# A change to a kernel

A Trainium2 kernel in raw Bass. Each change is traced through the code before it is run; then its result is given, and at the end why.

## The inputs

From the reference program:

~~~python
kernel_name = 'mk_adaln_attn_ffn_d1_seqx_r8_4a5e8a'
~~~

The reference program's inputs, by name, type and shape:

~~~text
x: float32 [32, 32, 256]
cond_2048: float32 [32, 256]
L0_cond_W_ih: float32 [256, 768]
L0_cond_W_hh: float32 [256, 768]
L0_cond_b_ih: float32 [768]
L0_cond_b_hh: float32 [768]
L0_attn_W_delta: float32 [256, 128]
L0_attn_W_dt: float32 [128, 256]
L0_attn_b_dt: float32 [256]
L0_attn_W_B: float32 [256, 16]
L0_attn_W_C: float32 [256, 16]
L0_attn_A_log: float32 [256, 16]
L0_attn_D: float32 [256]
L0_cond2_W_emb: float32 [256, 512]
L0_cond2_b_emb: float32 [512]
L0_cond2_g_norm: float32 [256]
L0_cond2_W_qkv: float32 [256, 768]
L0_cond2_g_q: float32 [16]
L0_cond2_g_k: float32 [16]
L0_cond2_W_out: float32 [256, 256]
L0_ffn_w1: float32 [1024, 256]
L0_ffn_b1: float32 [1024]
L0_ffn_ln_g: float32 [1024]
L0_ffn_ln_b: float32 [1024]
L0_ffn_w2: float32 [256, 1024]
L0_ffn_b2: float32 [256]
~~~

## The kernel

This version passes the check below. Parts that the changes do not touch are left out, as marked.

~~~python
from contextlib import ExitStack
import concourse.bass as bass
from concourse import mybir
F32 = mybir.dt.float32
BF16 = mybir.dt.bfloat16
ALU = mybir.AluOpType
ACT = mybir.ActivationFunctionType
AX = mybir.AxisListType
P = 128
B = 32
T = 32
D = 256
Q = D // P
N = 16
R = 128
TC = 4
NBLK = T // TC
STEP = Q * B
BLK = TC * STEP
W = STEP * N
PAD = TC
HEADS = 16
DH = D // HEADS
F = 1024
FK = F // P
TILES = B * T // P
MAGIC = 1.5 * 2.0 ** 23
EPS_Q, EPS_F = 1e-6, 1e-5
LEAST = 1e-5
def count(i, per, more):
    return i * per + more
def build(nc, t_in, out):
    with ExitStack() as ctx:
        def sb(name, shape, dt=F32):
            return ctx.enter_context(nc.sbuf_tensor(name, shape, dt))
        def pb(name, shape, dt=F32):
            return ctx.enter_context(nc.psum_tensor(name, shape, dt))
        def sem(name):
            return ctx.enter_context(nc.semaphore(name))
        xT = sb("xT", [P, Q, T * B])
        w_ih = sb("w_ih", [P, Q, 3 * D])
        w_hh = sb("w_hh", [P, Q, 4, 3 * STEP])
        w_delta = sb("w_delta", [P, Q, R])
        w_bc = sb("w_bc", [P, Q, 4 * 2 * N])
# ... lines 45 to 50 left out
        mean_ones = sb("mean_ones", [P, P])
        ident_b = sb("ident_b", [P, P], BF16)
        w1i = sb("w1i", [P, Q, F], BF16)
        w2i = sb("w2i", [P, FK, D], BF16)
# ... lines 55 to 98 left out
        banks = pb("banks", [P, 8, 512])
# ... lines 100 to 108 left out
        rstd = r1[:, 2048:3072]
        v_tok = decay[:].rearrange("p k q n c -> p (k q n c)").rearrange("p (i c) -> p i c", i=TILES)
        h_act = r1.rearrange("p (i c) -> p i c", i=TILES)
        r2 = read[:].rearrange("p k t q n c -> p (k t q n c)")
        k_split = r2[:, 0:4096].rearrange("p (q e c) -> p q e c", q=Q, e=2)
        qT = r2[:, 4096:6144].rearrange("p (q c) -> p q c", q=Q)
        xn = r2[:, 6144:8192].rearrange("p (q c) -> p q c", q=Q)
        oT = r2[:, 1024:1536].rearrange("p (k q c) -> p k q c", k=2, q=Q)
        pT = r2[:, 6144:8192].rearrange("p (k c) -> p k c", k=4)
        r3 = fed[:].rearrange("p t q n c -> p (t q n c)")
        rs = r3[:, 0:2048].rearrange("p (q c) -> p q c", q=Q)
        e_all = r3.rearrange("p (i c) -> p i c", i=TILES)
        z_tok = steps[:].rearrange("p k t q c -> p (k t q c)").rearrange("p (i c) -> p i c", i=TILES)
        unused = r2[:, 0:F]
        y_int = r3[:, 0:2048].bitcast(BF16).rearrange("p (k c) -> p k c", k=4)
        yiT = r3[:, 2048:4096].bitcast(BF16).rearrange("p (k j c) -> p k j c", k=4, j=FK)
        res = giT[:].rearrange("p k c -> p (k c)").rearrange("p (i c) -> p i c", i=TILES)
        outs = r2[:, 6144:8192].rearrange("p (i c) -> p i c", i=TILES)
        xiT = w_hh[:].rearrange("p q j c -> p (q j c)")[:, 0:T * B].bitcast(BF16).rearrange("p (q c) -> p q c", q=Q)
        r4 = state[:].rearrange("p k q n c -> p (k q n c)")
        x_rnd = r4.rearrange("p (i c) -> p i c", i=TILES)
        x_int = w_ih[:].rearrange("p q c -> p (q c)")[:, 0:T * B].bitcast(BF16).rearrange("p (i c) -> p i c", i=TILES)
        mx = sb("mx", [P, TILES, HEADS])
        den = sb("den", [P, TILES, HEADS])
        st = sb("st", [P, 8, TILES])
        bn = sb("bn", [P, TILES, 2, 6])
        mv = sb("mv", [P, TILES, 2])
        st2 = sb("st2", [P, 8, TILES])
        half_m = sb("half_m", [P, TILES])
        loaded = sem("loaded")
        loaded_x = sem("loaded_x")
        loaded_xr = sem("loaded_xr")
        rates_ready = sem("rates_ready")
        steps_ready = sem("steps_ready")
        bc_ready = sem("bc_ready")
        zeroed = sem("zeroed")
        read_pool = sem("read_pool")
# ... lines 146 to 216 left out
        oT_ready = sem("oT_ready")
        z_psum = sem("z_psum")
        zc_ready = sem("zc_ready")
        zsq_ready = sem("zsq_ready")
        zmx_ready = sem("zmx_ready")
# ... lines 222 to 224 left out
        xr1 = sem("xr1")
        xr2 = sem("xr2")
        xt_psum = sem("xt_psum")
        xt_ready = sem("xt_ready")
        h_psum = sem("h_psum")
        hb_ready = sem("hb_ready")
        silu_ready = sem("silu_ready")
        gelu_ready = sem("gelu_ready")
# ... lines 233 to 257 left out
        LOADS_X = [(w_ih, "w_ih"), (cols, "cols")]
        LOADS = [(h_init, "h_init"), (ident, "ident"), (b_hn, "b_hn"), (w_hh, "w_hh"),
                 (w_delta, "w_delta"), (w_bc, "w_bc"), (w_dt, "w_dt"), (a_log, "a_log"), (eye, "eye")]
        LOADS_B = [(w_emb, "w_emb"), (mean_ones, "mean_ones"), (w_out, "w_out"),
                   (w_qkv, "w_qkv"), (head_ones, "head_ones")]
        PROJ = [(g, c0, cn) for c0, cn in ((0, 2 * TC * B), (256, 384), (640, 384)) for g in range(6)]
        AHEAD = 6
        PROJ_BANKS = ys + spare
        SUM_FROM = (0, 0, 3, 8, N)
        def projections(i, s):
            return range(AHEAD + 2 * s, AHEAD + 2 * s + 2) if i == 0 else range(AHEAD + 8 + s, AHEAD + 9 + s)
        DVE_TILES = ((0, 1), (4, 5))
        POOL_TILES = ((2, 3), (6, 7))
        HALF = TILES // 2
        def values_bank(i):
            return 4 * (i % 2) if i < HALF else 0
        def z_bank(i):
            return 4 * (i % 2) if i < HALF else 4
        def wait_normed(engine, i):
            half, n = i // 4, i % 2
            engine.wait_ge(yd_ready if i in DVE_TILES[half] else yp_ready, 2 * half + n + 1)
        @block.sync
        def _(sp):
            sp.dma_start(xT[:, :, 0:256], t_in["xT"][:, :, 0:256]).then_inc(loaded_x, 16)
            for tile, name in LOADS_X:
                sp.dma_start(tile[:], t_in[name]).then_inc(loaded_x, 16)
            for tile, name in LOADS:
                sp.dma_start(tile[:], t_in[name]).then_inc(loaded, 16)
            sp.dma_start(xT[:, :, 256:], t_in["xT"][:, :, 256:]).then_inc(loaded_xr, 16)
            sp.dma_start(w_raw, t_in["w12"]).then_inc(loaded_w, 16)
            for tile, name in LOADS_B:
                sp.dma_start(tile[:], t_in[name]).then_inc(loaded_b, 16)
            for tile, name in ((b1_all, "b1"), (ln_g_all, "ln_g"), (ln_b_all, "ln_b"), (b2_all, "b2")):
                sp.dma_start(tile[:], t_in[name].broadcast_to(list(tile.shape))).then_inc(loaded_b, 16)
            for i in range(TILES):
                sp.wait_ge(out_ready, i + 1)
                sp.dma_start(out[i * P:(i + 1) * P, :], outs[:, i, :]).then_inc(stored, 16)
            sp.wait_ge(stored, 16 * TILES)
        B_IH, B_HH, B_DT, D_SKIP, B_EMB, G_NORM, G_Q, G_K, EVEN = 0, 6, 12, 14, 16, 20, 22, 23, 24
        ALL_B = 16 * (len(LOADS_B) + 4)
        @block.tensor
        def _(pe):
            def project(k):
                g, c0, cn = PROJ[k]
                bank = PROJ_BANKS[k % 4]
                if k == AHEAD:
                    pe.wait_ge(loaded_xr, 16)
                if k >= 4:
                    pe.wait_ge(gi_sb, k - 3)
                for q in range(Q):
                    mm = pe.matmul(bank[:, 0:cn], w_ih[:, q, g * P:(g + 1) * P], xT[:, q, c0:c0 + cn],
                                   start=(q == 0), stop=(q == Q - 1))
                mm.then_inc(gi_psum, 1)
# ... lines 311 to 315 left out
            def gru(i, par, s):
                bank = gates[s % 2]
                if isinstance(i, int) and i == 0 and s == 0:
                    pe.wait_ge(gi_g, AHEAD)
                pe.matmul(bank[:, 0:3 * STEP], ident[:],
                          gi[:, bass.ds(i * TC + s, 1), 0:3 * STEP].rearrange("p o c -> p (o c)"),
                          start=True, stop=False)
                pe.wait_ge(h_ready, count(i, TC, s + 1))
                prev = hs[:, 1 - par, TC - 1] if s == 0 else hs[:, par, s - 1]
                for q in range(Q):
                    for j in range(4):
                        mm = pe.matmul(bank[32 * j:32 * j + 32, 0:3 * STEP], prev[:, q, :], w_hh[:, q, j, :],
                                       start=False, stop=(q == Q - 1))
                mm.then_inc(gates_ready, 1)
            def low_rank(i, par):
                bank = prep[1 - par]
                for q in range(Q):
                    pe.matmul(bank[:, 0:TC * 2 * N], w_bc[:, q, :], hs[:, 1 - par, :, q, :],
                              start=(q == 0), stop=(q == Q - 1))
                for q in range(Q):
                    mm = pe.matmul(bank[:, 384:512], w_delta[:, q, :], hs[:, 1 - par, :, q, :],
                                   start=(q == 0), stop=(q == Q - 1))
                mm.then_inc(low_psum, 1)
            def step_size(i, par):
                bank = prep[1 - par]
                pe.wait_ge(low_ready, count(i, 1, 0))
                pe.wait_ge(bc_ready, count(i, 1, 0))
                for q in range(Q):
                    mm = pe.matmul(bank[:, 128:384].rearrange("p (t q b) -> p t q b", t=TC, q=Q)[:, :, q, :],
                                   w_dt[:, q * P:(q + 1) * P], low[:], start=True, stop=True)
                mm.then_inc(v_psum, 1)
            def sum_states(i, par, s):
                bank = ys[1 - par]
                if s == 1:
                    pe.wait_ge(read_ready, count(i, 1, -1))
                    pe.wait_ge(read_pool, count(i, 3, -3))
                for n in range(SUM_FROM[s], SUM_FROM[s + 1]):
                    mm = pe.matmul(bank[:, 0:BLK], ident[:],
                                   read[:, 1 - par, :, :, n, :].rearrange("p t q c -> p (t q) c"),
                                   start=(n == 0), stop=(n == N - 1))
                if s == TC - 1:
                    mm.then_inc(y_done, 1)
            def decay_rates(i, par, s):
                if s == 0:
                    pe.wait_ge(steps_ready, count(i, 4, -4))
                for q in range(Q):
                    pe.wait_ge(decay_ready, count(i, Q * TC, Q * s + q + 1 - 2 * Q * TC))
                    pe.matmul(spare[q][:], steps[:, par, s, q, :], rates[:, q].rearrange("p n c -> p (n c)"),
                              start=True, stop=True).then_inc(da_ready, 1)
            def modulation():
                pe.wait_ge(loaded_b, ALL_B)
                for c in range(2 * Q):
                    for q in range(Q):
                        pe.matmul(prep[1][:, c * B:(c + 1) * B], w_emb[:, q, c * P:(c + 1) * P], h_init[:, q, :],
                                  start=(q == 0), stop=(q == Q - 1))
                pe.wait_ge(wsum_ready, 4)
                for half in range(2):
                    mm = pe.matmul(prep[1][:, 4 * B:4 * B + 2], mean_ones[:], w_sum[:, half], start=(half == 0),
                                   stop=(half == 1))
                mm.then_inc(emb_psum, 1)
            def body(i, par, do_gru, do_prep, do_big, do_y):
                for s in range(TC):
                    if do_gru:
                        gru(i, par, s)
                    if isinstance(i, int) and i < 2:
                        for k in projections(i, s):
                            project(k)
                        if i == 1 and s == 0:
                            modulation()
                    if do_big and s == 0:
                        decay_rates(i, par, 0)
                    if s == 0 and do_prep:
                        if not do_gru:
                            pe.wait_ge(h_ready, T + 1)
                        low_rank(i, par)
                    if do_big and s + 1 < TC:
                        decay_rates(i, par, s + 1)
                    if s == 1 and do_prep:
                        step_size(i, par)
                    if do_y and s > 0:
                        sum_states(i, par, s)
            body(0, 0, True, False, False, False)
# ... lines 398 to 412 left out
            for i in range(TILES):
                for q in range(Q):
                    at = (i % 2) * D + q * P
                    mm = pe.transpose(banks[:, 4 + i // 2, at:at + P], x2[:, q, i * P:(i + 1) * P], ident[:])
                mm.then_inc(rt_psum, 1)
            pe.wait_ge(xn_ready, Q)
# ... lines 419 to 443 left out
            def logits(i):
                if i == 0:
                    pe.wait_ge(qk_ready, 6)
                elif i == 1:
                    pe.wait_ge(v_ready, TILES)
                else:
                    pe.wait_ge(sub_ready, i - 1)
                for half in range(Q):
# ... lines 452 to 458 left out
            def values(i):
                if i == 0:
                    pe.wait_ge(sub_ready, TILES)
                if 2 <= i <= HALF:
                    pe.wait_ge(zc_ready, i - 1)
                if i == HALF:
                    pe.wait_ge(oT_ready, HALF)
                if i > HALF:
                    pe.wait_ge(oT_ready, i)
                pe.wait_ge(pT_ready, i + 1)
                p_of = pT[:, i % 4].rearrange("p (g h c) -> p g h c", g=4, h=Q)
                for half in range(Q):
                    for r in range(4):
                        for g in range(4):
                            f = half * P + 32 * g
                            mm = pe.matmul(banks[32 * g:32 * g + 32, values_bank(i) + r, 64 * half:64 * half + 64],
                                           v_tok[32 * r:32 * r + 32, i, f:f + 32],
                                           p_of[32 * r:32 * r + 32, g, half, :], start=True, stop=True)
                mm.then_inc(pv_psum, 1)
            def project_out(i):
                pe.wait_ge(oT_ready, i + 1)
                for q in range(Q):
                    mm = pe.matmul(banks[:, z_bank(i), 256:512], oT[:, i % 2, q, :], w_out[:, q, :],
                                   start=(q == 0), stop=(q == Q - 1))
                mm.then_inc(z_psum, 1)
            def turn_x(i):
                if i % HALF == 0:
                    pe.wait_ge(xr2, i // HALF + 1)
                if i >= 1:
                    pe.wait_ge(xt_ready, i)
                if i == 0:
                    pe.wait_ge(oT_ready, HALF)
                at = banks[:, 5, 0:P].bitcast(BF16)
                for q in range(Q):
                    mm = pe.transpose(at[:, q * P:(q + 1) * P], x_int[:, i, q * P:(q + 1) * P], ident_b[:])
                mm.then_inc(xt_psum, 1)
            def first_layer(i):
                pe.wait_ge(xt_ready, i + 1)
                if i >= 1:
                    pe.wait_ge(hb_ready, i)
                for n in range(2):
                    for q in range(Q):
                        mm = pe.matmul(banks[:, 6 + n], xiT[:, q, i * P:(i + 1) * P],
                                       w1i[:, q, n * 512:(n + 1) * 512], start=(q == 0), stop=(q == Q - 1))
                mm.then_inc(h_psum, 1)
            for i in range(TILES):
                logits(i)
            for i in range(TILES):
                values(i)
                if i >= 1:
                    project_out(i - 1)
                if i >= HALF:
                    turn_x(i - HALF)
                    first_layer(i - HALF)
            project_out(TILES - 1)
            for i in range(HALF, TILES):
                turn_x(i)
            for i in range(HALF, TILES):
                first_layer(i)
            def turn_h(i):
                pe.wait_ge(yq2, i + 1)
                if i >= 2:
                    pe.wait_ge(yt_ready, i - 1)
                at = banks[:, i % 2].bitcast(BF16)
                for j in range(FK):
                    mm = pe.transpose(at[:, j * P:(j + 1) * P], y_int[:, i % 4, j * P:(j + 1) * P], ident_b[:])
                mm.then_inc(yt_psum, 1)
            def second_layer(i):
                pe.wait_ge(yt_ready, i + 1)
                if i >= 2:
                    pe.wait_ge(out_ready, i - 1)
                for j in range(FK):
                    mm = pe.matmul(banks[:, 2 + i % 2, 0:D], yiT[:, i % 4, j, :], w2i[:, j, :],
                                   start=(j == 0), stop=(j == FK - 1))
                mm.then_inc(o_psum, 1)
# ... lines 534 to 539 left out
        def _(act):
            def project(k):
                g, c0, cn = PROJ[k]
                act.wait_ge(gi_psum, k + 1)
                if k >= 4:
                    act.wait_ge(gi_g, k - 3)
                act.activation(giT[:, k % 4, 0:cn], PROJ_BANKS[k % 4][:, 0:cn], ACT.Identity,
                               bias=b_rzn[:, g:g + 1]).then_inc(gi_sb, 1)
# ... lines 548 to 553 left out
            def weight_sum(k):
                w, half = k // 2, k % 2
                if k == 0:
                    act.wait_ge(loaded_w, 16)
                else:
                    act.wait_ge(wsum_ready, k)
                act.activation(unused_abs, w_raw[:, w, half * 1024:(half + 1) * 1024], ACT.Abs,
                               accum_out=w_sum[:, half, w:w + 1]).then_inc(wsum_ready, 1)
            def gru_rz(i, s):
                act.wait_ge(gates_ready, count(i, TC, s + 1))
                act.activation(rz[:], gates[s % 2][:, 0:4 * B], ACT.Tanh, scale=0.5).then_inc(rz_ready, 1)
            def gru_n(i, s):
                act.wait_ge(npre_ready, count(i, TC, s + 1))
                act.activation(n_gate[:], n_pre[:], ACT.Tanh).then_inc(n_ready, 1)
            def exp_decay(i, s):
                for q in range(Q):
                    act.wait_ge(da_ready, count(i, Q * TC, Q * s + q + 1 - 2 * Q * TC))
                    if q == 0:
                        act.wait_ge(kept_ready, count(i, TC, s + 1 - 2 * TC))
                    act.activation(decay[:, s % 2, q].rearrange("p n c -> p (n c)"), spare[q][:], ACT.Exp,
                                   scale=-1.0).then_inc(decay_ready, 1)
            def copy_low(i, par):
                act.wait_ge(low_psum, count(i, 1, 0))
                act.activation(low[:], prep[1 - par][:, 384:512], ACT.Copy).then_inc(low_ready, 1)
                for q in range(Q):
                    to = x2T[:, q, :, bass.ds(i * TC + (PAD - TC), TC)].rearrange("p b t -> p t b")
                    act.activation(to, hs[:, 1 - par, :, q, :], ACT.Copy,
                                   scale=cols[:, D_SKIP + q:D_SKIP + q + 1]).then_inc(dh_ready, 1)
            def soft_exp(i, par):
                act.wait_ge(v_psum, count(i, 1, 0))
                for q in range(Q):
                    act.activation(sp_e[:, :, q, :],
                                   prep[1 - par][:, 128:384].rearrange("p (t q b) -> p t q b", t=TC, q=Q)[:, :, q, :],
                                   ACT.Exp, bias=cols[:, B_DT + q:B_DT + q + 1]).then_inc(spe_ready, 1)
            def soft_log(i, par):
                act.wait_ge(spm_ready, count(i, 1, 0))
                act.activation(sp_l[:], sp_e[:], ACT.Ln, bias=1.0).then_inc(spl_ready, 1)
            def spread_steps(i, par):
                act.wait_ge(delta_ready, count(i, 2, 0))
                if isinstance(i, int) and i == 1:
                    act.wait_ge(zeroed, 2)
                for j in range(4):
                    act.activation(steps[32 * j:32 * j + 32, 1 - par, :, :, 32 * j:32 * j + 32].rearrange("p t q b -> p (t q) b"),
                                   deltaT[32 * j:32 * j + 32].rearrange("p t q b -> p (t q) b"), ACT.Copy).then_inc(steps_ready, 1)
            def body(i, par, do_gru, do_prep, do_big):
                for s in range(TC):
                    if do_gru:
                        gru_rz(i, s)
                        gru_n(i, s)
                    if isinstance(i, int) and i < 2:
                        for k in projections(i, s):
                            project(k)
                    if isinstance(i, int) and i == 0 and s >= 2:
                        weight_sum(2 * s - 4)
                        weight_sum(2 * s - 3)
                    if do_big and s == 0:
                        exp_decay(i, 0)
                    if do_prep and s == 0:
                        copy_low(i, par)
                    if do_big and s + 1 < TC:
                        exp_decay(i, s + 1)
                    if do_prep and s == 1:
                        soft_exp(i, par)
                    if do_prep and s == 2:
                        soft_log(i, par)
                    if do_prep and s == 3:
                        spread_steps(i, par)
            body(0, 0, True, False, False)
# ... lines 622 to 651 left out
            for i in range(TILES):
                act.wait_ge(sub_ready, i + 1)
                act.activation(e_all[:, i], e_all[:, i], ACT.Exp).then_inc(exp_ready, 1)
            def even_heads(i):
                act.wait_ge(pv_psum, i + 1)
                o_of = banks[:, values_bank(i):values_bank(i) + 4, 0:128].rearrange("p r (h e c) -> p h e r c", h=Q, e=2)
                if i >= 2:
                    act.wait_ge(z_psum, i - 1)
                for half in range(Q):
                    act.activation(oT[:, i % 2, half].rearrange("p (r c) -> p r c", r=4), o_of[:, half, 0], ACT.Copy,
                                   scale=cols[:, EVEN:EVEN + 1]).then_inc(oe_ready, 1)
            def take_z(i):
                act.wait_ge(z_psum, i + 1)
                act.activation(z_tok[:, i], banks[:, z_bank(i), 256:512], ACT.Copy).then_inc(zc_ready, 1)
                act.wait_ge(zc_ready, i + 1)
                if i >= 1:
                    act.wait_ge(zsq_ready, i)
                act.activation(unused[:, 0:D], z_tok[:, i], ACT.Square, accum_out=st[:, 0, i:i + 1]).then_inc(zsq_ready, 1)
            def copy_x(i):
                act.wait_ge(xt_psum, i + 1)
                act.activation(xiT[:, :, i * P:(i + 1) * P], banks[:, 5, 0:P].bitcast(BF16).rearrange("p (q c) -> p q c", q=Q),
                               ACT.Copy).then_inc(xt_ready, 1)
            def silu(i):
                act.wait_ge(hb_ready, i + 1)
                act.activation(h_act[:, i], h_act[:, i], ACT.Silu).then_inc(silu_ready, 1)
            def gelu(i):
                act.wait_ge(silu_ready, i + 1)
                act.activation(h_act[:, i], h_act[:, i], ACT.Gelu).then_inc(gelu_ready, 1)
            for i in range(TILES):
                even_heads(i)
                if i >= 1:
                    take_z(i - 1)
                if i >= HALF:
                    copy_x(i - HALF)
                    if i > HALF:
                        silu(i - HALF - 1)
            take_z(TILES - 1)
            silu(HALF - 1)
            for i in range(HALF):
                gelu(i)
                copy_x(HALF + i)
            for i in range(HALF, TILES):
                silu(i)
            for i in range(HALF, TILES):
                gelu(i)
            def square(pair):
                for i in (2 * pair, 2 * pair + 1):
                    wait_normed(act, i)
                    if i >= 1:
                        act.wait_ge(ysq_ready, i)
                    act.activation(unused, h_act[:, i], ACT.Square, accum_out=st2[:, 3, i:i + 1]).then_inc(ysq_ready, 1)
            def scale_round(pair):
                act.wait_ge(ysc_ready, pair + 1)
                act.wait_ge(ymx_ready, 2 * pair + 2)
                for i in (2 * pair, 2 * pair + 1):
                    act.activation(h_act[:, i], h_act[:, i], ACT.Identity, scale=st2[:, 7, i:i + 1],
                                   bias=MAGIC).then_inc(yr_ready, 1)
            def copy_turned(pair):
                for i in (2 * pair, 2 * pair + 1):
                    act.wait_ge(yt_psum, i + 1)
                    act.activation(yiT[:, i % 4].rearrange("p j c -> p (j c)"), banks[:, i % 2].bitcast(BF16), ACT.Copy).then_inc(yt_ready, 1)
# ... lines 713 to 717 left out
        def _(dve):
# ... lines 719 to 721 left out
            def project(k):
                g, c0, cn = PROJ[k]
                dve.wait_ge(gi_sb, k + 1)
                at = (g if g < 4 else g + 2) * B
                dve.transpose(gi[:, c0 // B:(c0 + cn) // B, at:at + B],
                              giT[:, k % 4, 0:cn].rearrange("p (t b) -> p t b", b=B)).then_inc(gi_g, 1)
            dve.wait_ge(loaded, 16 * len(LOADS))
# ... lines 729 to 733 left out
            def gru_mid(i, par, s):
                prev = hg[:, 1 - par, TC - 1] if s == 0 else hg[:, par, s - 1]
                dve.wait_ge(rz_ready, count(i, TC, s + 1))
                dve.scalar_tensor_tensor(r_hn[:], rz[:, 0:STEP], 1.0, gates[s % 2][:, 2 * STEP:3 * STEP], ALU.add,
                                         ALU.mult).then_inc(rhn_ready, 1)
                dve.tensor_scalar(z_rest[:], rz[:, STEP:2 * STEP], -0.5, 0.5, ALU.mult, ALU.add).then_inc(z_ready, 1)
                dve.wait_ge(hg_ready, count(i, TC, s + 1))
                dve.scalar_tensor_tensor(z_h2[:], rz[:, STEP:2 * STEP], 1.0, prev, ALU.add, ALU.mult).then_inc(z_ready, 1)
                dve.wait_ge(rhn_ready, count(i, TC, s + 1))
                dve.scalar_tensor_tensor(n_pre[:], r_hn[:], 0.5,
                                         gi[:, bass.ds(i * TC + s, 1), 3 * STEP:].rearrange("p o c -> p (o c)"),
                                         ALU.mult, ALU.add).then_inc(npre_ready, 1)
            def gru_end(i, par, s):
                dve.wait_ge(n_ready, count(i, TC, s + 1))
                dve.wait_ge(z_ready, count(i, 2 * TC, 2 * s + 2))
                dve.tensor_tensor(z_n[:], z_rest[:], n_gate[:], ALU.mult).then_inc(zn_ready, 1)
                if s == 0 and not (isinstance(i, int) and i < 2):
                    dve.wait_ge(v_psum, count(i, 1, -1))
                    dve.wait_ge(ug_ready, count(i, 1, -1))
# ... lines 753 to 758 left out
            def over_n(tile, s):
                return tile[:, s, :].rearrange("p (q c) -> p q c", q=Q).unsqueeze(2).broadcast_to([P, Q, N, 32])
            def states_of(par, s, which):
                at = 2 * N * s + N * which
                return bc[:, par, at:at + N].unsqueeze(1).broadcast_to([P, Q, N]).unsqueeze(3).broadcast_to([P, Q, N, 32])
            def feed(i, par, s):
                if s == 0:
                    dve.wait_ge(ug_ready, count(i, 1, -1))
                    dve.wait_ge(bc_ready, count(i, 1, -1))
                dve.wait_ge(state_ready, count(i, TC, s + 1 - 2 * TC))
                dve.tensor_tensor(fed[:, s], over_n(u_g[:, par], s), states_of(par, s, 0), ALU.mult).then_inc(fed_ready, 1)
            def keep(i, par, s):
                dve.wait_ge(decay_ready, count(i, Q * TC, Q * s + 2 * Q - 2 * Q * TC))
                dve.wait_ge(state_ready, count(i, TC, s - TC))
                dve.tensor_tensor(kept[:], decay[:, s % 2], state[:, (s + 1) % 2], ALU.mult).then_inc(kept_ready, 1)
            def read_out(i, par, s):
                dve.wait_ge(state_ready, count(i, TC, s + 1 - TC))
                dve.tensor_tensor(read[:, par, s], state[:, s % 2], states_of(par, s, 1), ALU.mult).then_inc(read_ready, 1)
            def turn_y(i, par):
                dve.wait_ge(y_done, count(i, 1, -1))
                dve.wait_ge(x2_ready, count(i, 1, -1))
                dve.transpose(yT[:].rearrange("p t q b -> p (t q b)"), ys[1 - par][:, 0:BLK]).then_inc(yT_ready, 1)
                dve.wait_ge(yT_ready, count(i, 1, -1))
                dve.wait_ge(dh_ready, count(i, 2, -4))
                to = x2T[:, :, :, bass.ds(i * TC + (PAD - 3 * TC), TC)].rearrange("p q b t -> p (q b) t")
                dve.tensor_tensor(to, yT[:].rearrange("p t q b -> p (q b) t"), to, ALU.add).then_inc(x2_ready, 1)
            def make_rates():
                dve.wait_ge(a_ready_s, 1)
                for q in range(Q):
                    dve.tensor_tensor(rates[:, q], a_pos[:, q].unsqueeze(2).broadcast_to([P, N, 32]),
                                      eye[:].unsqueeze(1).broadcast_to([P, N, 32]), ALU.mult).then_inc(rates_ready, 1)
            def set_up():
# ... lines 791 to 799 left out
                dve.reciprocal(w_inv[:], w_scale[:]).then_inc(winv_ready, 1)
                dve.tensor_copy(ident_b[:], ident[:]).then_inc(small_ready, 1)
                dve.tensor_scalar(gq[:], cols[:, G_Q:G_Q + 1], DH ** -0.5, None, ALU.mult).then_inc(small_ready, 1)
                for e in range(2):
# ... lines 804 to 806 left out
            def quantise_weight(step):
                for w, to in enumerate((w1i[:].rearrange("p q c -> p (q c)"), w2i[:].rearrange("p q c -> p (q c)"))):
                    if step == 0:
                        dve.wait_ge(winv_ready, 1)
                        op = dve.tensor_scalar(w_raw[:, w], w_raw[:, w], w_inv[:, w:w + 1], MAGIC, ALU.mult, ALU.add)
                    elif step == 1:
                        dve.wait_ge(wq_done, w + 1)
                        op = dve.tensor_scalar(w_raw[:, w], w_raw[:, w], -MAGIC, -1.0, ALU.add, ALU.max)
                    else:
                        dve.wait_ge(wq_done, w + 3)
                        op = dve.tensor_scalar(to, w_raw[:, w], 1.0, None, ALU.min)
                    op.then_inc(wq_done, 1)
            def body(i, par, do_gru, do_prep, do_big, do_y):
                if do_big:
                    feed(i, par, 0)
                for s in range(TC):
# ... lines 823 to 838 left out
                    if do_prep and s == 3:
# ... lines 840 to 843 left out
                        dve.tensor_tensor(u_g[:, 1 - par], delta_g[:, 1 - par], hg[:, 1 - par], ALU.mult).then_inc(ug_ready, 1)
                    if isinstance(i, int) and i < 2:
                        for k in projections(i, s):
                            project(k)
                    if isinstance(i, int) and i == 0 and s == 3:
                        make_rates()
                    if isinstance(i, int) and i == 1:
                        if s == 0:
                            set_up()
                        else:
                            quantise_weight(s - 1)
                    if do_big:
                        keep(i, par, s)
                    if do_prep and s == 0:
                        dve.wait_ge(low_ready, count(i, 1, 0))
                        if not (isinstance(i, int) and i < 2):
                            dve.wait_ge(read_pool, count(i, 3, -3))
                        dve.transpose(bc[:, 1 - par], prep[1 - par][:, 0:TC * 2 * N]).then_inc(bc_ready, 1)
                    if do_big and s == 1:
                        read_out(i, par, 0)
                if do_y:
# ... lines 865 to 892 left out
            for c in range(2):
                for half in range(Q):
# ... lines 895 to 897 left out
                    if c == 0:
                        dve.scalar_tensor_tensor(qT[:, half], src, gq[:, 0:1], rs[:, half], ALU.mult, ALU.mult).then_inc(qk_ready, 1)
                    else:
                        for e in range(2):
                            dve.scalar_tensor_tensor(k_split[:, half, e], src, gk[:, e:e + 1], rs[:, half], ALU.mult,
                                                     ALU.mult).then_inc(qk_ready, 1)
            def less_max(i):
                s_of = banks[:, 4 * (i % 2):4 * (i % 2) + 4, 0:128].rearrange("p g (h c) -> p g h c", c=32)
                dve.wait_ge(s_psum, i + 1)
                dve.tensor_reduce(mx[:, i].rearrange("p (g h) -> p g h", g=4), s_of, AX.X, ALU.max).then_inc(mx_ready, 1)
                dve.wait_ge(mx_ready, i + 1)
                dve.tensor_tensor(e_all[:, i].rearrange("p (g h c) -> p g h c", g=4, c=32), s_of,
                                  mx[:, i].rearrange("p (g h) -> p g h", g=4).unsqueeze(3).broadcast_to([P, 4, 4, 32]),
                                  ALU.subtract).then_inc(sub_ready, 1)
            def invert_sums(i):
                dve.wait_ge(exp_ready, i + 1)
                dve.tensor_reduce(den[:, i], e_all[:, i].rearrange("p (h c) -> p h c", c=32), AX.X, ALU.add).then_inc(den_ready, 1)
                dve.wait_ge(den_ready, i + 1)
                dve.reciprocal(den[:, i], den[:, i]).then_inc(inv_ready, 1)
            def turn_probs(i):
                dve.wait_ge(p_ready, i + 1)
                if i >= 4:
                    dve.wait_ge(pv_psum, i - 3)
                dve.transpose(pT[:, i % 4], e_all[:, i]).then_inc(pT_ready, 1)
            def odd_heads(i):
                dve.wait_ge(oe_ready, 2 * i + 2)
                o_of = banks[:, values_bank(i):values_bank(i) + 4, 0:128].rearrange("p r (h e c) -> p h e r c", h=Q, e=2)
                for half in range(Q):
                    to = oT[:, i % 2, half].rearrange("p (r c) -> p r c", r=4)
                    last = dve.scalar_tensor_tensor(to, o_of[:, half, 1], cols[:, EVEN + 1:EVEN + 2], to, ALU.mult, ALU.add)
                last.then_inc(oT_ready, 1)
            def largest_z(i):
                dve.wait_ge(zc_ready, i + 1)
                dve.tensor_reduce(st[:, 1, i:i + 1], z_tok[:, i], AX.X, ALU.max, apply_absolute_value=True).then_inc(zmx_ready, 1)
            AFTER = 2
            for i in range(TILES):
# ... lines 934 to 940 left out
            def x_scales(half):
                at = slice(half * HALF, (half + 1) * HALF)
                dve.wait_ge(zsq_ready, (half + 1) * HALF)
                dve.wait_ge(zmx_ready, (half + 1) * HALF)
                dve.tensor_scalar(st[:, 2, at], st[:, 0, at], 1.0 / D, EPS_F, ALU.mult, ALU.add).then_inc(zms_ready, 1)
                dve.wait_ge(rz_root_ready, half + 1)
                dve.tensor_tensor(st[:, 4, at], st[:, 1, at], st[:, 3, at], ALU.mult).then_inc(xs, 1)
                dve.wait_ge(xs, 5 * half + 1)
                dve.tensor_scalar(st[:, 4, at], st[:, 4, at], LEAST, None, ALU.max).then_inc(xs, 1)
                dve.wait_ge(xs, 5 * half + 2)
                dve.reciprocal(st[:, 5, at], st[:, 4, at]).then_inc(xs, 1)
                dve.tensor_scalar(st[:, 6, at], st[:, 4, at], 1.0 / 127.0, w_scale[:, 0:1], ALU.mult, ALU.mult).then_inc(xs, 1)
                dve.wait_ge(xs, 5 * half + 4)
                dve.scalar_tensor_tensor(st[:, 7, at], st[:, 5, at], 127.0, st[:, 3, at], ALU.mult, ALU.mult).then_inc(xs, 1)
            def quantise_x(half):
                dve.wait_ge(xs, 5 * half + 5)
                tiles = range(half * HALF, (half + 1) * HALF)
                for i in tiles:
                    dve.tensor_scalar(x_rnd[:, i], z_tok[:, i], st[:, 7, i:i + 1], MAGIC, ALU.mult, ALU.add).then_inc(xr1, 1)
                dve.wait_ge(xr1, tiles[-1] + 1)
                dve.tensor_scalar(x_int[:, tiles[0]:tiles[-1] + 1], x_rnd[:, tiles[0]:tiles[-1] + 1], -MAGIC, None,
                                  ALU.add).then_inc(xr2, 1)
            def scale_back(i):
                dve.wait_ge(h_psum, i + 1)
                dve.scalar_tensor_tensor(h_act[:, i], banks[:, 6:8].rearrange("p k c -> p (k c)"), st[:, 6, i:i + 1],
                                         b1_all[:], ALU.mult, ALU.add).then_inc(hb_ready, 1)
            for i in range(TILES):
                if i + TILES - 2 * AFTER < TILES:
                    turn_probs(i + TILES - 2 * AFTER)
                odd_heads(i)
                if i >= 1:
                    largest_z(i - 1)
                if i == HALF:
                    x_scales(0)
                    quantise_x(0)
                if i > HALF:
                    scale_back(i - HALF - 1)
            largest_z(TILES - 1)
            scale_back(HALF - 1)
            x_scales(1)
            quantise_x(1)
            def two(k, pair):
                return st2[:, k, 2 * pair:2 * pair + 2]
            def moments(half):
                tiles = range(half * TILES // 2, (half + 1) * TILES // 2)
                for i in tiles:
                    dve.wait_ge(gelu_ready, i + 1)
                    for n in range(2):
                        dve.bn_stats(bn[:, i, n], h_act[:, i, n * 512:(n + 1) * 512]).then_inc(bn_ready, 1)
                for i in tiles:
                    dve.wait_ge(bn_ready, 2 * i + 2)
                    dve.bn_aggr(mv[:, i], bn[:, i].rearrange("p n c -> p (n c)")).then_inc(mv_ready, 1)
                dve.wait_ge(mv_ready, tiles[-1] + 1)
                dve.tensor_scalar(st2[:, 0, tiles[0]:tiles[-1] + 1], mv[:, tiles[0]:tiles[-1] + 1, 1], EPS_F, None,
                                  ALU.add).then_inc(var_ready, 1)
            def normalise_for_pool(half):
                dve.wait_ge(rv_ready, half + 1)
                for i in POOL_TILES[half]:
                    dve.tensor_scalar(h_act[:, i], h_act[:, i], mv[:, i, 0:1], st2[:, 1, i:i + 1], ALU.subtract,
                                      ALU.mult).then_inc(xh_ready, 1)
            def normalise(half):
                for k, i in enumerate(DVE_TILES[half]):
                    dve.scalar_tensor_tensor(h_act[:, i], h_act[:, i], mv[:, i, 0:1], ln_g_all[:], ALU.subtract,
                                             ALU.mult).then_inc(yg_ready, 1)
                for k, i in enumerate(DVE_TILES[half]):
                    dve.wait_ge(yg_ready, 2 * half + k + 1)
                    dve.scalar_tensor_tensor(h_act[:, i], h_act[:, i], st2[:, 1, i:i + 1], ln_b_all[:], ALU.mult,
                                             ALU.add).then_inc(yd_ready, 1)
            def largest(pair):
                for i in (2 * pair, 2 * pair + 1):
                    wait_normed(dve, i)
                    dve.tensor_reduce(st2[:, 4, i:i + 1], h_act[:, i], AX.X, ALU.max, apply_absolute_value=True).then_inc(ymx_ready, 1)
            def mean_square(pair):
                dve.wait_ge(ysq_ready, 2 * pair + 2)
                dve.tensor_scalar(two(3, pair), two(3, pair), 1.0 / F, EPS_F, ALU.mult, ALU.add).then_inc(ms_ready, 1)
            def token_scales(pair):
                dve.wait_ge(rm_ready, pair + 1)
                dve.wait_ge(ymx_ready, 2 * pair + 2)
                dve.tensor_tensor(two(4, pair), two(4, pair), two(5, pair), ALU.mult).then_inc(yq1, 1)
                dve.wait_ge(yq1, 4 * pair + 1)
                dve.tensor_scalar(two(4, pair), two(4, pair), LEAST, None, ALU.max).then_inc(yq1, 1)
                dve.wait_ge(yq1, 4 * pair + 2)
                dve.reciprocal(two(7, pair), two(4, pair)).then_inc(yq1, 1)
                dve.tensor_scalar(two(6, pair), two(4, pair), 1.0 / 127.0, w_scale[:, 1:2], ALU.mult, ALU.mult).then_inc(yq1, 1)
                dve.wait_ge(yq1, 4 * pair + 4)
                dve.scalar_tensor_tensor(two(7, pair), two(7, pair), 127.0, two(5, pair), ALU.mult, ALU.mult).then_inc(ysc_ready, 1)
            def to_integers(pair):
                for i in (2 * pair, 2 * pair + 1):
                    dve.wait_ge(yr_ready, i + 1)
                    if i >= 4:
                        dve.wait_ge(yt_psum, i - 3)
                    dve.tensor_scalar(y_int[:, i % 4], h_act[:, i], -MAGIC, None, ALU.add).then_inc(yq2, 1)
            def finish(pair):
                for i in (2 * pair, 2 * pair + 1):
                    dve.wait_ge(o_psum, i + 1)
                    dve.scalar_tensor_tensor(outs[:, i], banks[:, 2 + i % 2, 0:D], st2[:, 6, i:i + 1], res[:, i], ALU.mult,
                                             ALU.add).then_inc(out_ready, 1)
            moments(0)
            for i in range(HALF, TILES):
                scale_back(i)
            for step, which in ((normalise_for_pool, 0), (normalise, 0), (largest, 0), (moments, 1), (mean_square, 0), (normalise_for_pool, 1), (largest, 1), (token_scales, 0),
                                (mean_square, 1), (normalise, 1), (token_scales, 1), (to_integers, 0), (largest, 2),
                                (mean_square, 2), (to_integers, 1), (finish, 0), (token_scales, 2), (largest, 3),
                                (finish, 1), (mean_square, 3), (to_integers, 2), (token_scales, 3), (finish, 2),
                                (to_integers, 3), (finish, 3)):
                step(which)
        @block.gpsimd
        def _(pool):
            for q in range(Q):
                pool.memset(decay[:, 1, q, 0:1], 0.0).then_inc(decay_ready, 1)
            for h in range(2):
                pool.memset(state[:, 0, h, 0:1], 0.0).then_inc(kept_ready, 1)
            for s in range(TC):
                pool.memset(state[:, 1, :, s * (N // TC):(s + 1) * (N // TC)], 0.0).then_inc(state_ready, 1)
            for par in range(2):
                pool.memset(steps[:, par], 0.0).then_inc(zeroed, 1)
            pool.memset(read[:, 1, 0], 0.0).then_inc(read_ready, 1)
            for s in range(1, TC):
                pool.memset(read[:, 1, s], 0.0).then_inc(read_pool, 1)
# ... lines 1060 to 1063 left out
            def add_fed(i, par, s):
                pool.wait_ge(kept_ready, count(i, TC, s + 3 - 2 * TC))
                pool.wait_ge(fed_ready, count(i, TC, s + 1 - 2 * TC))
                if s == 2:
                    pool.wait_ge(read_ready, count(i, 1, 0))
                pool.tensor_tensor(state[:, s % 2], kept[:], fed[:, s], ALU.add).then_inc(state_ready, 1)
            def read_out(i, par, s):
                if s == 1:
                    pool.wait_ge(bc_ready, count(i, 1, -1))
                pool.wait_ge(state_ready, count(i, TC, s + 1 - TC))
                c = bc[:, par, 2 * N * s + N:2 * N * s + 2 * N].unsqueeze(1).broadcast_to([P, Q, N])
                pool.tensor_tensor(read[:, par, s], state[:, s % 2], c.unsqueeze(3).broadcast_to([P, Q, N, 32]),
                                   ALU.mult).then_inc(read_pool, 1)
            def body(i, par):
                add_fed(i, par, 0)
                add_fed(i, par, 1)
                read_out(i, par, 1)
                add_fed(i, par, 2)
                read_out(i, par, 2)
                add_fed(i, par, 3)
                read_out(i, par, 3)
# ... lines 1085 to 1097 left out
            for half in range(2):
                at = slice(half * HALF, (half + 1) * HALF)
                pool.wait_ge(zms_ready, half + 1)
                pool.tensor_tensor(st[:, 3, at], st[:, 2, at], half_m[:, at], ALU.pow).then_inc(rz_root_ready, 1)
            def inverse_roots(done, n, ready, from_row, to_row, at):
                pool.wait_ge(done, n)
                pool.tensor_tensor(st2[:, to_row, at], st2[:, from_row, at], half_m[:, at], ALU.pow).then_inc(ready, 1)
            def of_variances(half):
                inverse_roots(var_ready, half + 1, rv_ready, 0, 1, slice(half * TILES // 2, (half + 1) * TILES // 2))
            def of_squares(pair):
                inverse_roots(ms_ready, pair + 1, rm_ready, 3, 5, slice(2 * pair, 2 * pair + 2))
            def gain_and_bias(n):
                i = (POOL_TILES[0] + POOL_TILES[1])[n]
                pool.wait_ge(xh_ready, n + 1)
                pool.tensor_tensor(h_act[:, i], h_act[:, i], ln_g_all[:], ALU.mult).then_inc(pg_ready, 1)
                pool.wait_ge(pg_ready, n + 1)
                pool.tensor_tensor(h_act[:, i], h_act[:, i], ln_b_all[:], ALU.add).then_inc(yp_ready, 1)
            for step, which in ((of_variances, 0), (gain_and_bias, 0), (gain_and_bias, 1), (of_variances, 1), (of_squares, 0),
                                (gain_and_bias, 2), (of_squares, 1), (gain_and_bias, 3), (of_squares, 2), (of_squares, 3)):
                step(which)
def lay_out(inputs):
# ... lines 1119 to 1121 left out
    def rows(w):
        return w.reshape(-1, P, w.shape[1]).transpose(1, 0, 2)
    def columns(v):
        return v.reshape(-1, P).T
    return {
        "xT": g["x"].transpose(2, 1, 0).reshape(Q, P, T * B).transpose(1, 0, 2),
        "w_ih": rows(g["L0_cond_W_ih"]), "w_hh": rows(g["L0_cond_W_hh"]).reshape(P, Q, 3, Q, 4, 32).transpose(0, 1, 4, 2, 3, 5).reshape(P, Q, 4, 3 * STEP),
        "b_hn": np.broadcast_to(g["L0_cond_b_hh"][2 * D:].reshape(Q, 4, 32).transpose(1, 0, 2)[:, None], (4, B, Q, 32)).reshape(P, STEP),
        "w_delta": rows(g["L0_attn_W_delta"]),
        "w_bc": rows(np.concatenate([g["L0_attn_W_B"], g["L0_attn_W_C"]] * 4, axis=1)),
        "w_dt": g["L0_attn_W_dt"],
        "cols": np.concatenate([columns(g[k]) for k in ("L0_cond_b_ih", "L0_cond_b_hh", "L0_attn_b_dt", "L0_attn_D", "L0_cond2_b_emb",
                                                          "L0_cond2_g_norm")]
                               + [np.tile(g["L0_cond2_g_q"], P // DH)[:, None], np.tile(g["L0_cond2_g_k"], P // DH)[:, None],
# ... lines 1136 to 1144 left out
        "eye": np.tile(np.eye(32, dtype=np.float32), (4, 1)),
    }
def kernel(**inputs):
    import numpy as np
    import concourse.bacc as bacc
    from concourse.bass_utils import run_bass_kernel_spmd
    nc = bacc.Bacc("TRN2", target_bir_lowering=False, num_devices=1)
    arrays = {f"in_{k}": np.ascontiguousarray(v) for k, v in lay_out(inputs).items()}
    t_in = {k[3:]: nc.dram_tensor(k, a.shape, mybir.dt.from_np(a.dtype), kind="ExternalInput").ap()
            for k, a in arrays.items()}
    out = nc.dram_tensor("out_0", (B * T, D), F32, kind="ExternalOutput").ap()
    build(nc, t_in, out)
    r = run_bass_kernel_spmd(nc, [arrays], core_ids=[0])
    return r.results[0]["out_0"].reshape(B, T, D)
~~~

## The check

Each version is built for the chip and then run in the instruction-level simulator with its race detector on. The run must end, and the outputs must be finite and agree with the reference within bounds. A version can fail by a data race, a semaphore race, a deadlock, NaN or inf, wrong values, a read of memory that it has not written, or a refusal by the build. The simulator fills memory that was never written with NaN and refuses most reads of bytes that still belong to an earlier tile.

## Change 1, to the kernel above

~~~diff
--- before.py
+++ after.py
@@ -124,7 +124,7 @@
         yiT = r3[:, 2048:4096].bitcast(BF16).rearrange("p (k j c) -> p k j c", k=4, j=FK)
         res = giT[:].rearrange("p k c -> p (k c)").rearrange("p (i c) -> p i c", i=TILES)
         outs = r2[:, 6144:8192].rearrange("p (i c) -> p i c", i=TILES)
-        xiT = w_hh[:].rearrange("p q j c -> p (q j c)")[:, 0:T * B].bitcast(BF16).rearrange("p (q c) -> p q c", q=Q)
+        xiT = w_hh[:].rearrange("p q j c -> p (q j c)")[:, 0:T * B].bitcast(BF16).rearrange("p (i q c) -> p i q c", i=TILES, q=Q)
         r4 = state[:].rearrange("p k q n c -> p (k q n c)")
         x_rnd = r4.rearrange("p (i c) -> p i c", i=TILES)
         x_int = w_ih[:].rearrange("p q c -> p (q c)")[:, 0:T * B].bitcast(BF16).rearrange("p (i c) -> p i c", i=TILES)
@@ -273,6 +273,8 @@
             return 4 * (i % 2) if i < HALF else 0
         def z_bank(i):
             return 4 * (i % 2) if i < HALF else 4
+        def hidden_bank(i):
+            return 2 if i > HALF and i % 2 else 6
         def wait_normed(engine, i):
             half, n = i // 4, i % 2
             engine.wait_ge(yd_ready if i in DVE_TILES[half] else yp_ready, 2 * half + n + 1)
@@ -481,24 +483,25 @@
                     mm = pe.matmul(banks[:, z_bank(i), 256:512], oT[:, i % 2, q, :], w_out[:, q, :],
                                    start=(q == 0), stop=(q == Q - 1))
                 mm.then_inc(z_psum, 1)
-            def turn_x(i):
-                if i % HALF == 0:
-                    pe.wait_ge(xr2, i // HALF + 1)
-                if i >= 1:
-                    pe.wait_ge(xt_ready, i)
-                if i == 0:
+            def turn_x(half):
+                pe.wait_ge(xr2, half + 1)
+                if half == 0:
                     pe.wait_ge(oT_ready, HALF)
-                at = banks[:, 5, 0:P].bitcast(BF16)
-                for q in range(Q):
-                    mm = pe.transpose(at[:, q * P:(q + 1) * P], x_int[:, i, q * P:(q + 1) * P], ident_b[:])
+                at = banks[:, 5].bitcast(BF16).rearrange("p (i q c) -> p i q c", i=HALF, q=Q)
+                for i in range(HALF):
+                    for q in range(Q):
+                        mm = pe.transpose(at[:, i, q], x_int[:, half * HALF + i, q * P:(q + 1) * P], ident_b[:])
                 mm.then_inc(xt_psum, 1)
             def first_layer(i):
-                pe.wait_ge(xt_ready, i + 1)
-                if i >= 1:
+                pe.wait_ge(xt_ready, i // HALF + 1)
+                if i > HALF + 1:
+                    pe.wait_ge(hb_ready, i - 1)
+                elif i >= 1:
                     pe.wait_ge(hb_ready, i)
+                bank = hidden_bank(i)
                 for n in range(2):
                     for q in range(Q):
-                        mm = pe.matmul(banks[:, 6 + n], xiT[:, q, i * P:(i + 1) * P],
+                        mm = pe.matmul(banks[:, bank + n], xiT[:, i, q, :],
                                        w1i[:, q, n * 512:(n + 1) * 512], start=(q == 0), stop=(q == Q - 1))
                 mm.then_inc(h_psum, 1)
             for i in range(TILES):
@@ -507,12 +510,13 @@
                 values(i)
                 if i >= 1:
                     project_out(i - 1)
-                if i >= HALF:
-                    turn_x(i - HALF)
-                    first_layer(i - HALF)
+                if i == HALF:
+                    turn_x(0)
+                if i > HALF:
+                    first_layer(i - HALF - 1)
             project_out(TILES - 1)
-            for i in range(HALF, TILES):
-                turn_x(i)
+            first_layer(HALF - 1)
+            turn_x(1)
             for i in range(HALF, TILES):
                 first_layer(i)
             def turn_h(i):
@@ -667,9 +671,9 @@
                 if i >= 1:
                     act.wait_ge(zsq_ready, i)
                 act.activation(unused[:, 0:D], z_tok[:, i], ACT.Square, accum_out=st[:, 0, i:i + 1]).then_inc(zsq_ready, 1)
-            def copy_x(i):
-                act.wait_ge(xt_psum, i + 1)
-                act.activation(xiT[:, :, i * P:(i + 1) * P], banks[:, 5, 0:P].bitcast(BF16).rearrange("p (q c) -> p q c", q=Q),
+            def copy_x(half):
+                act.wait_ge(xt_psum, half + 1)
+                act.activation(xiT[:, half * HALF:(half + 1) * HALF].rearrange("p i q c -> p (i q c)"), banks[:, 5].bitcast(BF16),
                                ACT.Copy).then_inc(xt_ready, 1)
             def silu(i):
                 act.wait_ge(hb_ready, i + 1)
@@ -681,15 +685,16 @@
                 even_heads(i)
                 if i >= 1:
                     take_z(i - 1)
-                if i >= HALF:
-                    copy_x(i - HALF)
-                    if i > HALF:
-                        silu(i - HALF - 1)
+                if i == HALF:
+                    copy_x(0)
+                if i > HALF + 1:
+                    silu(i - HALF - 2)
             take_z(TILES - 1)
+            silu(HALF - 2)
             silu(HALF - 1)
+            copy_x(1)
             for i in range(HALF):
                 gelu(i)
-                copy_x(HALF + i)
             for i in range(HALF, TILES):
                 silu(i)
             for i in range(HALF, TILES):
@@ -962,7 +967,8 @@
                                   ALU.add).then_inc(xr2, 1)
             def scale_back(i):
                 dve.wait_ge(h_psum, i + 1)
-                dve.scalar_tensor_tensor(h_act[:, i], banks[:, 6:8].rearrange("p k c -> p (k c)"), st[:, 6, i:i + 1],
+                bank = hidden_bank(i)
+                dve.scalar_tensor_tensor(h_act[:, i], banks[:, bank:bank + 2].rearrange("p k c -> p (k c)"), st[:, 6, i:i + 1],
                                          b1_all[:], ALU.mult, ALU.add).then_inc(hb_ready, 1)
             for i in range(TILES):
                 if i + TILES - 2 * AFTER < TILES:
@@ -976,9 +982,9 @@
                 if i > HALF:
                     scale_back(i - HALF - 1)
             largest_z(TILES - 1)
-            scale_back(HALF - 1)
             x_scales(1)
             quantise_x(1)
+            scale_back(HALF - 1)
             def two(k, pair):
                 return st2[:, k, 2 * pair:2 * pair + 2]
             def moments(half):
@@ -1035,9 +1041,9 @@
                     dve.wait_ge(o_psum, i + 1)
                     dve.scalar_tensor_tensor(outs[:, i], banks[:, 2 + i % 2, 0:D], st2[:, 6, i:i + 1], res[:, i], ALU.mult,
                                              ALU.add).then_inc(out_ready, 1)
-            moments(0)
             for i in range(HALF, TILES):
                 scale_back(i)
+            moments(0)
             for step, which in ((normalise_for_pool, 0), (normalise, 0), (largest, 0), (moments, 1), (mean_square, 0), (normalise_for_pool, 1), (largest, 1), (token_scales, 0),
                                 (mean_square, 1), (normalise, 1), (token_scales, 1), (to_integers, 0), (largest, 2),
                                 (mean_square, 2), (to_integers, 1), (finish, 0), (token_scales, 2), (largest, 3),
~~~

### Trace

1. Hunks in order.
 - `xiT`: same bytes of `w_hh`, now indexed (i q c).
 - New `hidden_bank(i)`: 2 for i = 5, 7, else 6.
 - `turn_x(half)`: eight transposes fill bank 5, with one `xt_psum` increment. Its per-tile wait on `xt_ready` goes.
 - `first_layer`: waits `xt_ready` at i // 4 + 1, `hb_ready` at i - 1 from i = 6; writes `hidden_bank(i)` and the next bank.
 - PE loop: `turn_x(0)` at i = 4, `first_layer(i - 5)` from i = 5, then `first_layer(3)`, `turn_x(1)`, `first_layer(4..7)`.
 - `copy_x(half)`: one copy per half.
 - ACT loop: `copy_x(0)` at i = 4, `silu(i - 6)` from i = 6, `copy_x(1)` after `silu(3)`.
 - DVE: `scale_back` reads `hidden_bank`; `scale_back(3)` moves after `quantise_x(1)`; `moments(0)` moves after `scale_back(4..7)`.

2. Shapes. `xiT` is 1024 fp32 words, that is 2048 bf16 = 8 x 2 x 128. Bank 5 is 512 fp32 = 1024 bf16 = 4 x 2 x 128. `copy_x(1)` writes `xiT[:, 4:8]`, 1024 contiguous values. The matmul reads `xiT[:, i, q, :]`, 128 columns in the order the transposes wrote. Each transpose output starts at a multiple of 256 bytes with an even run, so the Trainium skill's page on PSUM puts every element at its own address. ACT reads bf16 from PSUM and writes SBUF, which is legal. Nothing wrong in the layout.

3. Does `turn_x(0)` hit live data in bank 5? `values(3)` used banks 4-7, read by `even_heads(3)` and `odd_heads(3)`. `pe.wait_ge(oT_ready, HALF)` asks for 4, and odd_heads(3) had waited `oe_ready` 8, so both readers are finished. From i = 4, values uses banks 0-3 and z uses bank 4. Refill by `turn_x(1)`: PE already passed `xt_ready` 1 in first_layer(0), so copy_x(0) has read bank 5.

4. Hidden banks.
 - i = 1..4 use bank 6 and wait `hb_ready` i.
 - i = 5 uses banks 2 and 3 and waits `hb_ready` 5. The earlier users there are values(7) and its readers, and `project_out(7)` waited `oT_ready` 8.
 - i = 6 uses bank 6 after `hb_ready` 5 (scale_back(4)).
 - i = 7 uses banks 2 and 3 after `hb_ready` 6 (scale_back(5)).
 - `second_layer(0)` writes bank 2 later. It depends on `yq2`, issued by DVE after moments(1), whose `gelu_ready` 8 rests on silu(7) and `hb_ready` 8. Scale_back(7) is over by then.

5. Can the new order lock?
 - turn_x(0) needs xr2 1, from zsq_ready 4 and zmx_ready 4, that is take_z(3) after project_out(3). PE issued that before turn_x(0), and ACT issues take_z(3) before copy_x(0).
 - At DVE i = 5, scale_back(0) needs h_psum 1, from first_layer(0), which needs only xt_ready 1.
 - At ACT i = 6, silu(0) needs hb_ready 1, from DVE i = 5.
 - Tail: scale_back(2) lets first_layer(3) start. x_scales(1) needs zsq_ready 8, from take_z(7), which ACT issues before silu(2).
 - scale_back(3) releases first_layer(4) and silu(3), then copy_x(1). turn_x(1) needs xr2 2, supplied before scale_back(3).
 - scale_back(7) needs first_layer(7) at hb_ready 6. moments(0) needs gelu(0..3), issued after copy_x(1). No cycle.

6. The removed waits. In the old order at i = 5, PE ran `turn_x(1)` and then `first_layer(1)`, which waited `xt_ready` 2. That increment came from the old copy_x(1), which ACT issued after `take_z(4)`. At i = 6 `first_layer(2)` waited 3, behind take_z(5); at i = 7 `first_layer(3)` waited 4, behind take_z(6). Question: did these also protect bank 4, where `z_bank(i)` returns 4 for every i >= 4?

7. Accesses in bank 4, columns 256:512: `project_out(i)` writes `banks[:, z_bank(i), 256:512]`, and `take_z(i)` reads the same columns into `z_tok[:, i]`. So project_out(5) must come after take_z(4) has finished, `zc_ready` 5. PE's new order up to there:
 - values(5): oT_ready 5, pT_ready 6.
 - project_out(4): oT_ready 5, z_psum becomes 5.
 - first_layer(0): xt_ready 1.
 - values(6): oT_ready 6, pT_ready 7.
 - project_out(5): oT_ready 6.

8. Does any of these imply zc_ready 5?
 - xt_ready 1 comes from copy_x(0), at ACT i = 4, after take_z(3) only.
 - oT_ready 6 comes from odd_heads(5), which waits oe_ready 12, from even_heads(5). ACT issues `even_heads(i)` and only then `take_z(i - 1)`, so even_heads(5) precedes take_z(4).
 - On DVE, odd_heads(5) precedes largest_z(4), the first DVE wait on zc_ready 5.
 - pT_ready 7 comes from turn_probs(6), at DVE i = 2.
 - The `zc_ready` wait in values is under `if 2 <= i <= HALF`, so values(5) and values(6) lack it.
 - `hb_ready` 1 does follow largest_z(4), but first_layer(1) is issued after project_out(5).
No path remains. The write of project_out(5) and the read of take_z(4) touch the same bytes of bank 4, unordered.

9. Was project_out(4) still covered against take_z(3)? Yes: turn_x(0) waits xr2 1, which needs zsq_ready 4. For project_out(6), the strongest new fact is hb_ready 1 in first_layer(1), giving zc_ready 5 where 6 is needed; oT_ready 7 comes from even_heads(6), ahead of take_z(5). For project_out(7), hb_ready 2 gives zc_ready 6 where 7 is needed. The same gap occurs three times.

10. Could timing hide it? The 32 small matmuls of values(6) stand before project_out(5), so take_z(4) may usually finish in time and the numbers may come out right. That is only spacing, not an order. The Trainium skill's page on PSUM requires guarding by bank and quadrant, since a TensorE write against a ScalarE read there is a collision.

11. Remaining places. `x_scales(1)` ahead of scale_back(3) writes st columns 4:8, while scale_back(3) reads `st[:, 6, 3:4]`; these are disjoint. quantise_x(1) writes tiles 4..7 of `x_int`, and turn_x(0) reads 0..3. The definition of `r1` behind `h_act` is left out, and scale_back(0..2) keep their DVE slots.

12. Weighing: layout, hidden banks and progress hold. The fault is the lost order between take_z(4) and project_out(5) on bank 4, repeated for 5/6 and 6/7. A race detector that follows semaphores should report project_out(5) first. Wrong values would need an unlucky overlap and rank lower. The forecast is a data race.

Verdict before the run: it fails with a data race (chance of passing: 6 in 100).

### Result

The version failed with a data race.

~~~text
PsumBankConflict: PSUM bank conflict (core 0): PE WRITE(banks) and the earlier Activation READ(banks) both use PSUM bank 4, partitions 0-31, and nothing orders them: the earlier instruction is Activation instruction #285 and engine PE is only synchronized with Activation instructions through #284.
Prior Instruction I-1984 : ACT Activation wait:S[z_psum]>=5 out=[dt.float32@steps_set+1024:[[2048, 128], [1, 256]]] in=[dt.float32@banks_set+2304:[[4096, 128], [1, 256]], 0, 1, 0] func=ActivationFunctionType.Copy  update:S[zc_ready]++1
Current Instruction I-1254 :  PE Matmult wait:S[oT_ready]>=6 out=[dt.float32@banks_set+2304:[[4096, 128], [1, 256]]] in=[dt.float32@w_out_set:[[512, 128], [1, 256]], dt.float32@read_set+1280:[[8192, 128], [1, 128]]] start_tensor_calc=True stop_tensor_calc=False tile_size=(128, 128) tile_position=(0, 0) 
~~~

## Trying a fix

Step 8 found this: I-1254 (oT_ready >= 6) is project_out(5), I-1984 (z_psum >= 5) is take_z(4), and both address bank 4 at 2304 = 4 x 512 + 256. Waiting for zc_ready i in project_out also covers step 9's pairs.

~~~diff
--- before.py
+++ after.py
@@ -479,4 +479,6 @@
                 mm.then_inc(pv_psum, 1)
             def project_out(i):
+                if i > HALF:
+                    pe.wait_ge(zc_ready, i)
                 pe.wait_ge(oT_ready, i + 1)
                 for q in range(Q):
~~~

For i = 5, 6, 7 the write waits until take_z(i - 1) has finished reading. ACT issues take_z(i - 1) in its turn i, and its z_psum i comes from project_out(i - 1), already issued. silu(0), ahead of take_z(6), needs only first_layer(0) and scale_back(0), so no cycle forms. The remaining risk is a second fault behind the first, in the moved tail or in left-out lines; the printed order shows none. Chance of passing: 91 in 100.

The patched version passed the check.

The pass confirms that the `zc_ready` wait cures the fault for tiles 5 to 7; project_out(4) is rightly left to `xr2` 1. Nothing of the change is taken back. In the forecast, "needs only" is too narrow: DVE reaches scale_back(0) after odd_heads(5) and largest_z(4), still without a cycle. No hunk was tested alone, and the patched version was not run on a chip.

## Why change 1 failed

A bank that the next tile reuses needs a wait that follows the previous tile's read. Before the change the per-tile `xt_ready` waits gave it, since ACT issued the old `copy_x(i - HALF)` after `take_z(i - 1)`.

A chip is exposed too. The Trainium skill's PSUM page says a TensorE write beside a ScalarE read in one bank and quadrant raises `PSUM_COLLISION` if they overlap in time, and that colliding readers mostly get wrong data.

The trace in hindsight. The forecast was right. Steps 6 to 8 decided it. Step 9's later pairs, `project_out(6)` with `take_z(5)` and `project_out(7)` with `take_z(6)`, hold on a recount (`zc_ready` known to 5 and 6, needed 6 and 7). The message of the failing run names only the first pair; the patched version orders both by the same added wait. Step 10's "may usually finish in time" is a guess that no run settles. The message leaves steps 2 to 5 untested, but the patched version keeps that layout and those hidden banks, and it passed.

To carry over. When per-tile hand-offs are merged into one per half, list what each removed semaphore wait also ordered. In particular, check that before each new write to a reused PSUM bank there is still a wait that can pass only after the earlier read has ended, directly or through other semaphores.
